# A change to a kernel

A Trainium2 kernel in Tile for eight cores. Each change is traced through the code before it is run; then its result is given, and at the end why.

## The inputs

From the reference program:

~~~python
kernel_name = 'mk_macaron_d1_jaxref_r8_32f7de'
~~~

The reference program's inputs, by name, type and shape, before any split over the cores:

~~~text
L0_attn_x: bfloat16 [8, 512, 128]
L0_attn_q_w: bfloat16 [128, 128]
L0_attn_q_b: bfloat16 [128]
L0_attn_kv_w: bfloat16 [128, 256]
L0_attn_kv_b: bfloat16 [256]
L0_attn_o_w: bfloat16 [128, 128]
L0_attn_o_b: bfloat16 [128]
L0_ffn_ln_gamma: bfloat16 [128]
L0_ffn_ln_beta: bfloat16 [128]
L0_ffn_abel_w: bfloat16 [128, 128]
L0_ffn_abel_b: bfloat16 [128]
L0_ffn_moe_gate_w: bfloat16 [128, 8]
L0_ffn_moe_gate_b: bfloat16 [8]
L0_ffn_ew1: bfloat16 [8, 128, 256]
L0_ffn_eb1: bfloat16 [8, 256]
L0_ffn_ew2: bfloat16 [8, 256, 128]
L0_ffn_eb2: bfloat16 [8, 128]
L0_ffn_gens: bfloat16 [3, 128, 128]
L0_ffn_gc_w: bfloat16 [256, 1]
L0_ffn_gc_b: bfloat16 [1]
~~~

## The kernel

This version passes the check below.

~~~python
import math
import ml_dtypes
import numpy as np
from concourse import bass, mybir
F32 = mybir.dt.float32
BF = mybir.dt.bfloat16
HF = mybir.dt.float16
AF = mybir.ActivationFunctionType
ALU = mybir.AluOpType
AX = mybir.AxisListType
P = 128
T = 512
NT = 4
NH = 16
HD = 8
E = 8
EPS = 1e-5
SQ = 2
LAT = 0.13
_S177 = math.sqrt(177.0)
X3 = 2.0 / 3.0
X1 = X3 * (1 + _S177) / 88
X2 = X3 * (1 + _S177) / 352
X4 = (-271 + 29 * _S177) / (315 * X3)
X5 = 11 * (-1 + _S177) / (1260 * X3)
X6 = 11 * (-9 + _S177) / (5040 * X3)
X7 = (89 - _S177) / (5040 * X3 * X3)
Y2 = (857 - 58 * _S177) / 630
def input_shard_spec():
    return {"L0_attn_x": (("core_a", "core_b", "hbm"), None, None)}
class K:
    pass
def _consts():
    k = np.arange(P)
    ca = np.zeros((P, 2 * P), np.float16)
    ca[:, 0:P] = np.eye(P)
    ca[:, P:] = k[:, None] <= k[None, :]
    t = np.arange(T)
    cb = np.zeros((19, 3, 512), np.float32)
    cb[0:3, 0] = np.stack([np.ones(T), (t // 16) * 16, t % 16])
    for i in range(16):
        cb[3 + i, 0] = (t % 256) // 16 == i
    slope = np.arange(1, NH + 1) / NH
    cq = cb[:, 1].reshape(19, NH, 32)
    ck = cb[:, 2].reshape(19, NH, 32)
    cq[0, :, 10] = slope
    cq[0, :, 11] = slope
    cq[1, :, 8] = -1
    cq[2, :, 9] = -1
    ck[0, :, 8] = slope
    ck[0, :, 9] = slope
    ck[1, :, 10] = 1
    ck[2, :, 11] = 1
    for i in range(16):
        cq[3 + i, :, 12 + i] = 1
        ck[3 + i, :, 12:12 + i] = -30000.0
    return ca, cb.reshape(19, 1536).astype(np.float16)
def kernel(tc, ins, outs):
    with tc.sbuf_pool(name="w", bufs=1) as wp, tc.sbuf_pool(name="act", bufs=1) as ap, \
         tc.sbuf_pool(name="rot", bufs=2) as rp, tc.psum_pool(name="ps", bufs=1) as pp:
        _Kernel(tc, ins, outs, wp, ap, rp, pp).build()
class _Kernel:
    def __init__(self, tc, ins, outs, wp, ap, rp, pp):
        self.tc, self.nc, self.out = tc, tc.nc, outs[0]
        self.I = {k[3:]: v for k, v in ins.items()}
        self.wp, self.ap, self.rp, self.pp = wp, ap, rp, pp
        self.ev, self.parked, self.now, self.sn, self.pf = {}, {}, 0.0, 0, 0.55e-3
    def m(self, shape, dt, name):
        return self.pp.tile(shape, dt, name=name, tag="m", bufs=4)
    def s(self, shape, dt, name):
        return self.pp.tile(shape, dt, name=name, tag="s", bufs=2)
    def fire(self, name):
        self.ev[name] = self.now
        for st in self.parked.pop(name, []):
            st[0] = max(st[0], self.now)
            self.live.append(st)
    def spawn(self, g, bias=0.0):
        self.feed([self.now, bias + self.bias, self.count, g, None])
        self.count += 1
    def feed(self, st):
        while True:
            keep = self.now, self.bias
            self.now, self.bias = st[0], st[1]
            v = next(st[3], None)
            self.now, self.bias = keep
            if v is None:
                return
            if isinstance(v, str):
                if v not in self.ev:
                    self.parked.setdefault(v, []).append(st)
                    st[4] = None
                    return
                st[0] = max(st[0], self.ev[v])
            elif isinstance(v, tuple):
                st[4] = v
                self.live.append(st)
                return
            else:
                st[0] += v
    def run(self, stages):
        self.live, self.count, self.bias, free = [], 0, 0.0, {}
        for t, bias, g in stages:
            self.now = t
            self.spawn(g, bias)
        while self.live:
            go = lambda st: max(st[0], free.get(st[4][0], 0.0)) if st[4] else st[0]
            st = min(self.live, key=lambda st: (go(st) + st[1], st[2]))
            self.live.remove(st)
            if st[4]:
                eng, dur = st[4]
                free[eng] = go(st) + dur
                st[0] = free[eng] + LAT
            self.feed(st)
        assert not self.parked, list(self.parked)
    def pe(self, cols):
        return ("P", cols * self.pf)
    def sslot(self):
        self.sn += 1
        if self.sn > 2:
            yield "s%d" % (self.sn - 2)
    def gelu(self, **kw):
        self.nc.scalar.activation(func=AF.Gelu, **kw)
    def exp(self, **kw):
        self.nc.scalar.activation(func=AF.Exp, **kw)
    def loads(self):
        nc, I, wp = self.nc, self.I, self.wp
        row = lambda a: a.rearrange("(o p) -> o p", o=1)
        ca_np, cb_np = _consts()
        wt = lambda shape, name, dt=BF: wp.tile(shape, dt, name=name)
        self.x = x = self.ap.tile([P, 2, 2, P], BF, name="x")
        xr = I["attn_x"][0].rearrange("(h p t) c -> p h t c", h=2, t=2)
        ca = wt([P, 2 * P], "ca", HF)
        self.ew1, self.ew2 = ew1, ew2 = wt([P, E, 2 * P], "ew1"), wt([P, E, 2, P], "ew2")
        self.brow = brow = wt([1, 3 * P + 32], "brow")
        gw, gens = wt([P, E], "gw"), wt([P, 3, P], "gens")
        self.gcab, self.gcb = gcab, gcb = wt([P, P], "gcab"), wt([P, 1], "gcb")
        self.eb2, self.abw = eb2, abw = wt([E, P], "eb2"), wt([P, P], "abw")
        rows, erow = wt([4, P], "rows"), wt([E, P, 2], "erow")
        self.warm = warm = wp.tile([P, 1], F32, name="warm")
        nc.vector.memset(warm[:], 0.0)
        nc.scalar.activation(out=warm[:], in_=warm[:], func=AF.Gelu)
        self.dum = wt([P, P], "dum")
        nc.vector.memset(self.dum[:], 0.0)
        self.ones = ones = wp.tile([1, P], BF, name="ones")
        nc.vector.memset(ones[:], 1.0)
        self.mhalf = wp.tile([P, NT], F32, name="mhalf")
        nc.vector.memset(self.mhalf[:], -0.5)
        idx = nc.vector.partition_id() % 3
        w1 = lambda a, b: nc.sync.dma_start(out=ew1[:, a:b], in_=I["ffn_ew1"][a:b].rearrange("e p h -> p e h"))
        w2 = lambda a, b: nc.sync.dma_start(out=ew2[:, a:b], in_=I["ffn_ew2"][a:b].rearrange("e (p c) d -> p e c d", c=2))
        nc.sync.dma_start(out=x[:, 0], in_=xr[:, 0])
        nc.sync.dma_start(out=ca[:], in_=nc.inline_tensor(ca_np, "ca_c")[:, :])
        nc.sync.dma_start(out=gens[:], in_=I["ffn_gens"].rearrange("n p c -> p n c"))
        nc.sync.dma_start(out=x[:, 1], in_=xr[:, 1])
        nc.gpsimd.dma_start(out=rows[0:1, :], in_=row(I["ffn_ln_gamma"]))
        nc.gpsimd.dma_start(out=rows[1:2, :], in_=row(I["ffn_ln_beta"]))
        nc.gpsimd.dma_start(out=rows[2:4, :], in_=I["ffn_gc_w"].rearrange("(c p) o -> (c o) p", p=P))
        self.gbb = gbb = wt([P, E], "gbb")
        nc.gpsimd.dma_start(out=gbb[:], in_=row(I["ffn_moe_gate_b"]).broadcast_to([P, E]))
        nc.sync.dma_start(out=erow[:], in_=I["ffn_eb1"].rearrange("e (p c) -> e p c", c=2))
        w1(0, 2)
        nc.sync.dma_start(out=gw[:], in_=I["ffn_moe_gate_w"][:, :])
        w2(0, 2)
        w1(2, 4)
        nc.sync.dma_start(out=eb2[:], in_=I["ffn_eb2"][:, :])
        w2(2, 4)
        w1(4, 8)
        w2(4, 8)
        sd = nc.sync.dma_start
        sd(out=abw[:], in_=I["ffn_abel_w"][:, :])
        sd(out=brow[:, 0:P], in_=row(I["ffn_abel_b"]))
        sd(out=gcab[:], in_=I["ffn_gc_w"][0:P].rearrange("p o -> o p").broadcast_to([P, P]))
        sd(out=gcb[:], in_=row(I["ffn_gc_b"]).broadcast_to([P, 1]))
        self.qw, self.kvw, self.ow = qw, kvw, ow = wt([P, P], "qw"), wt([P, 2 * P], "kvw"), wt([P, P], "ow")
        self.cb, self.qbr = cb, qbr = wt([19, 3, 512], "cb", HF), wt([1, 2, P], "qbr")
        sd(out=qw[:], in_=I["attn_q_w"][:, :])
        sd(out=kvw[:], in_=I["attn_kv_w"][:, :])
        sd(out=cb[:].rearrange("p a b -> p (a b)"), in_=nc.inline_tensor(cb_np, "cb_c")[:, :])
        sd(out=qbr[:, 0, :], in_=row(I["attn_q_b"]))
        sd(out=qbr[:, 1, :], in_=row(I["attn_kv_b"][0:P]))
        sd(out=brow[:, P + 32:2 * P + 32], in_=row(I["attn_kv_b"][P:2 * P]))
        sd(out=ow[:], in_=I["attn_o_w"][:, :])
        sd(out=brow[:, 2 * P + 32:3 * P + 32], in_=row(I["attn_o_b"]))
        self.identb = ca[:, 0:P]
        self.idx, self.gens = idx, gens
        self.ident = wp.tile([P, P], F32, name="ident")
        nc.scalar.copy(out=self.ident[:], in_=self.identb)
        self.cols = wp.tile([P, 20], F32, name="cols")
        self.gw32 = wp.tile([P, E], F32, name="gw32")
        self.tri = wp.tile([P, P], BF, name="tri")
        self.erow, self.rows, self.gw, self.ca = erow, rows, gw, ca
        self.Rb = wp.tile([P, P + 1], HF, name="Rb")
    def cols_stage(self):
        nc = self.nc
        yield self.pe(200)
        ct = self.m([P, 20], F32, "ct")
        for c in range(2):
            nc.tensor.matmul(ct[:, 8 * c:8 * c + 8], lhsT=self.erow[:, :, c], rhs=self.identb[0:E, 0:E], start=True, stop=True)
        nc.tensor.matmul(ct[:, 16:20], lhsT=self.rows[:], rhs=self.identb[0:4, 0:4], start=True, stop=True)
        yield "A", 0.17
        nc.scalar.copy(out=self.cols[:], in_=ct[:])
        nc.scalar.copy(out=self.gw32[:], in_=self.gw[:])
        self.fire("cols")
    def attn_consts(self):
        nc, wp = self.nc, self.wp
        yield "G", 0.23
        nc.gpsimd.tensor_copy(out=self.tri[:], in_=self.ca[:, P:2 * P])
        sc = 1.0 / math.sqrt(HD)
        self.qwp = wp.tile([P, NH, 32], HF, name="qwp")
        self.kwp = wp.tile([P, NH, 32], HF, name="kwp")
        self.vaug = self.ap.tile([P, NT, NH, 16], HF, name="vaug")
        yield "G", 0.455
        nc.gpsimd.memset(self.qwp[:], 0.0)
        yield "G", 0.455
        nc.gpsimd.memset(self.kwp[:], 0.0)
        yield "G", 0.88
        nc.gpsimd.memset(self.vaug[:], 1.0)
        yield 3.0
        hd = lambda a: a.rearrange("p (h d) -> p h d", d=HD)
        self.crhs = self.cb[:, 0, :]
        self.cq = self.cb[:, 1, :].rearrange("p (h d) -> p h d", d=32)
        self.ck = self.cb[:, 2, :].rearrange("p (h d) -> p h d", d=32)
        yield "G", 0.257
        nc.gpsimd.tensor_scalar(out=self.qwp[:, :, 0:HD], in0=hd(self.qw[:]), scalar1=sc, scalar2=0.0, op0=ALU.mult, op1=ALU.add)
        yield "G", 0.23
        nc.gpsimd.tensor_copy(out=self.kwp[:, :, 0:HD], in_=hd(self.kvw[:, 0:P]))
        yield "G", 0.49
        nc.gpsimd.tensor_scalar(out=self.cq[0:1, :, 0:HD], in0=hd(self.qbr[:, 0, :]), scalar1=sc, scalar2=0.0, op0=ALU.mult, op1=ALU.add)
        nc.gpsimd.tensor_copy(out=self.ck[0:1, :, 0:HD], in_=hd(self.qbr[:, 1, :]))
        self.fire("consts")
    def attn_rows(self):
        nc = self.nc
        self.cqk = self.ap.tile([P, 4, 2, T], HF, name="cqk")
        yield "consts"
        yield "eF"
        def evac(g, i, ps):
            yield "A", 0.478
            nc.scalar.copy(out=self.cqk[:, g, i, :], in_=ps[:])
            self.fire("cqk%d_%d" % (g, i))
        for g in range(4):
            for i, c_ in enumerate((self.cq, self.ck)):
                if g > 0:
                    yield "cqk%d_%d" % (g - 1, i)
                yield self.pe(T)
                ps = self.m([P, T], F32, "cps")
                nc.tensor.matmul(ps[:], lhsT=c_[:, 4 * g:4 * g + 4, :].rearrange("p a b -> p (a b)"), rhs=self.crhs, start=True, stop=True)
                self.spawn(evac(g, i, ps), 0.2)
    def expm(self):
        nc, wp, tc = self.nc, self.wp, self.tc
        t2 = lambda n: wp.tile([P, 2, P], F32, name=n)
        stt = nc.vector.scalar_tensor_tensor
        g, rA, tA, l0 = t2("g32"), t2("ex_rA"), t2("ex_tA"), t2("ex_l0")
        u, a2, l, r, t0 = t2("ex_u"), t2("ex_a2"), t2("ex_l"), t2("ex_r"), t2("ex_t")
        yield "V", 0.135
        nc.vector.tensor_scalar(out=g[:, 0, :], in0=self.gens[:, bass.ds(self.idx, 1), :].rearrange("p o c -> p (o c)"),
                                scalar1=2.0 ** -SQ, scalar2=None, op0=ALU.mult)
        yield "P", 0.21
        tp = self.m([P, P], F32, "ext")
        nc.tensor.transpose(tp[:], g[:, 0, :], self.ident[:])
        yield "A", 0.16
        nc.scalar.copy(out=g[:, 1, :], in_=tp[:])
        self.fire("ex_g")
        def prod(l, r):
            ps = self.m([P, 2, P], F32, "exps")
            nc.tensor.matmul(ps[:, 0, :], lhsT=l[:, 1, :], rhs=r[:, 0, :], start=True, stop=True)
            nc.tensor.matmul(ps[:, 1, :], lhsT=r[:, 0, :], rhs=l[:, 1, :], start=True, stop=True)
            return ps
        def low():
            yield "G", 0.257
            i4 = wp.tile([P, P], F32, name="ex_i4")
            nc.gpsimd.tensor_scalar(out=i4[:], in0=self.ident[:], scalar1=X4, scalar2=0.0, op0=ALU.mult, op1=ALU.add)
            yield "G", 0.363
            nc.gpsimd.tensor_scalar(out=rA[:], in0=g[:], scalar1=X5, scalar2=0.0, op0=ALU.mult, op1=ALU.add)
            yield "G", 0.82
            for k in range(2):
                nc.gpsimd.tensor_tensor(out=rA[:, k, :], in0=rA[:, k, :], in1=i4[:], op=ALU.add)
            self.fire("ex_rA0")
            yield "G", 0.82
            for k in range(2):
                nc.gpsimd.tensor_tensor(out=tA[:, k, :], in0=g[:, k, :], in1=self.ident[:], op=ALU.add)
            yield "ex_a2"
            yield "V", 0.335
            stt(out=tA[:], in0=a2[:], scalar=Y2, in1=tA[:], op0=ALU.mult, op1=ALU.add)
            self.fire("ex_tA")
        def square(a2p):
            yield "A", 0.264
            nc.scalar.copy(out=a2[:], in_=a2p[:])
            self.fire("ex_a2")
            yield "G", 0.363
            nc.gpsimd.tensor_scalar(out=l0[:], in0=a2[:], scalar1=X3, scalar2=0.0, op0=ALU.mult, op1=ALU.add)
            yield "ex_rA0"
            yield "V", 0.335
            stt(out=rA[:], in0=a2[:], scalar=X6, in1=rA[:], op0=ALU.mult, op1=ALU.add)
            self.fire("ex_rA")
        self.spawn(low())
        yield "P", 0.6
        a2p = prod(g, g)
        self.spawn(square(a2p))
        yield "V", 0.335
        stt(out=u[:], in0=a2p[:], scalar=X2 / X1, in1=g[:], op0=ALU.mult, op1=ALU.add)
        yield "ex_a2"
        yield "P", 0.53
        a4p = prod(a2, u)
        yield "ex_rA"
        yield "V", 0.67
        stt(out=l[:], in0=a4p[:], scalar=X1, in1=l0[:], op0=ALU.mult, op1=ALU.add)
        stt(out=r[:], in0=a4p[:], scalar=X7 * X1, in1=rA[:], op0=ALU.mult, op1=ALU.add)
        yield "P", 0.53
        a8p = prod(l, r)
        yield "ex_tA"
        yield "V", 0.335
        nc.vector.tensor_tensor(out=t0[:], in0=a8p[:], in1=tA[:], op=ALU.add)
        cur = t0
        for s_ in range(SQ - 1):
            yield "P", 0.53
            ps = prod(cur, cur)
            yield "V", 0.331
            cur = t2("ex_s%d" % s_)
            nc.vector.tensor_copy(out=cur[:], in_=ps[:])
        yield "P", 0.53
        ps = prod(cur, cur)
        yield "V", 0.2
        send = wp.tile([P, P], F32, name="ex_send")
        nc.vector.tensor_copy(out=send[:], in_=ps[:, bass.ds((2 - self.idx) // 2, 1), :].rearrange("p o c -> p (o c)"))
        yield "G", 0.1
        allE = wp.tile([P, 8, P], F32, name="allE")
        with tc.collective(replica_groups=[list(range(8))], shared_outs=[allE[:]], sems=1) as cc:
            (recv,) = cc.sems
            cc.remote_dma_broadcast_einops(allE[:], send[:], remote_sem=recv, repeat="R p f -> S p R f")
            cc.wait_inc(recv, 16, acquire=[allE[:]])
        yield 4.6
        yield "P", 0.27
        vps = self.m([P, P], F32, "vps")
        nc.tensor.matmul(vps[:], lhsT=allE[:, 1, :], rhs=allE[:, 0, :], start=True, stop=True)
        yield "V", 0.2
        v = wp.tile([P, P], F32, name="ex_v")
        nc.vector.tensor_copy(out=v[:], in_=vps[:])
        yield "P", 0.53
        rps = self.m([P, 2, P], F32, "rps")
        nc.tensor.matmul(rps[:, 1, :], lhsT=allE[:, 2, :], rhs=v[:], start=True, stop=True)
        nc.tensor.matmul(rps[:, 0, :], lhsT=v[:], rhs=allE[:, 2, :], start=True, stop=True)
        yield "V", 0.2
        rT = wp.tile([P, P], F32, name="rT")
        nc.vector.tensor_copy(out=rT[:], in_=rps[:, 1, :])
        yield "P", 0.14
        rg = self.m([P, 1], F32, "rg")
        nc.tensor.matmul(rg[:], lhsT=rT[:], rhs=self.cols[:, 19:20], start=True, stop=True)
        yield "A", 0.16
        nc.scalar.copy(out=self.Rb[:, 0:P], in_=rps[:, 0, :])
        yield "V", 0.07
        nc.vector.tensor_copy(out=self.Rb[:, P:P + 1], in_=rg[:])
        self.fire("R")
    def stats(self, xin):
        nc = self.nc
        mv = self.rp.tile([P, 2, 2], F32, name="mv", bufs=4)
        st = self.rp.tile([P, 2, 6], F32, name="st", bufs=3)
        for t in range(2):
            nc.vector.bn_stats(out=st[:, t, :], in_=xin[:, t, :])
        for t in range(2):
            nc.vector.bn_aggr(out=mv[:, t, :], in_=st[:, t, :])
        return mv
    def rsqrt_affine(self, mv, a, b, name):
        nc = self.nc
        v = self.rp.tile([P, 2], F32, name="v_" + name)
        r = self.rp.tile([P, 2], F32, name="r_" + name)
        nc.vector.tensor_scalar(out=v[:], in0=mv[:, :, 1], scalar1=a, scalar2=b, op0=ALU.mult, op1=ALU.add)
        yield "G", 0.68
        nc.gpsimd.tensor_tensor(out=r[:], in0=v[:], in1=self.mhalf[:, 0:2], op=ALU.pow)
        return r
    def ffn_tiles(self, nt, n):
        ap = self.ap
        F = K()
        F.nt, F.n = nt, n
        F.xnT = ap.tile([P, nt, P], HF, name="xnT" + n)
        F.xnf = ap.tile([P, nt, P], F32, name="xnf" + n)
        F.w = ap.tile([P, nt, E], F32, name="wgt" + n)
        F.wb = ap.tile([P, nt, E], HF, name="wb" + n)
        F.base = ap.tile([P, nt, P], F32, name="base" + n)
        F.ab = ap.tile([P, nt, P], HF, name="ab" + n)
        F.agl = ap.tile([P, nt], F32, name="agl" + n)
        F.ms = ap.tile([P, nt, P], HF, name="ms" + n)
        return F
    def ffn_norm(self, F, xin, t0, ev):
        nc, rp = self.nc, self.rp
        n = F.n + str(t0)
        yield "V", 0.85
        mv = self.stats(xin)
        rr = yield from self.rsqrt_affine(mv, 1.0 + EPS, EPS * EPS, "rr")
        yield "V", 0.512
        z = rp.tile([P, 2, P], F32, name="zf")
        for t in range(2):
            nc.vector.tensor_scalar(out=z[:, t, :], in0=xin[:, t, :], scalar1=mv[:, t, 0:1], scalar2=rr[:, t:t + 1],
                                    op0=ALU.subtract, op1=ALU.mult)
        self.spawn(self.ffn_base(F, xin, t0, mv), 0.25)
        yield self.pe(700)
        zt = self.m([P, 2, P], F32, "zt")
        for t in range(2):
            nc.tensor.transpose(zt[:, t, :], z[:, t, :], self.ident[:])
        yield "cols"
        g, b = self.cols[:, 16:17], self.cols[:, 17:18]
        xnT, xnf = F.xnT[:, t0:t0 + 2], F.xnf[:, t0:t0 + 2]
        def half():
            if F.nt == 4:
                yield "A", 0.451
                nc.scalar.activation(out=xnT, in_=zt[:], func=AF.Identity, scale=g, bias=b)
            else:
                yield "V", 0.452
                nc.vector.tensor_scalar(out=xnT, in0=zt[:], scalar1=g, scalar2=b, op0=ALU.mult, op1=ALU.add)
            self.fire("xnT" + n)
        self.spawn(half())
        yield "V", 0.452
        nc.vector.tensor_scalar(out=xnf, in0=zt[:], scalar1=g, scalar2=b, op0=ALU.mult, op1=ALU.add)
        self.fire("xnf" + n)
    def ffn_base(self, F, xin, t0, mv):
        nc, rp = self.nc, self.rp
        yield "V", 0.07
        r = yield from self.rsqrt_affine(mv, 1.0, EPS, "r")
        ca = rp.tile([P, 2], F32, name="ca_")
        cb = rp.tile([P, 2], F32, name="cb_")
        yield "G", 0.65
        nc.gpsimd.tensor_scalar(out=ca[:], in0=r[:], scalar1=0.5, scalar2=1.0, op0=ALU.mult, op1=ALU.add)
        nc.gpsimd.tensor_tensor(out=cb[:], in0=r[:], in1=mv[:, :, 0], op=ALU.mult)
        nc.gpsimd.tensor_scalar(out=cb[:], in0=cb[:], scalar1=-0.5, scalar2=0.0, op0=ALU.mult, op1=ALU.add)
        for t in range(2):
            yield "G", 0.42
            nc.gpsimd.tensor_scalar(out=F.base[:, t0 + t, :], in0=xin[:, t, :], scalar1=ca[:, t:t + 1], scalar2=cb[:, t:t + 1],
                                    op0=ALU.mult, op1=ALU.add)
        self.fire("base%s%d" % (F.n, t0))
    def ffn_gate(self, F):
        nc, rp, nt = self.nc, self.rp, F.nt
        lg = None
        for h in range(nt // 2):
            yield "xnf%s%d" % (F.n, 2 * h)
            for t in range(2 * h, 2 * h + 2):
                yield self.pe(300 if nt == 4 else 500)
                if lg is None:
                    lg = self.m([P, nt, E], F32, "lg")
                nc.tensor.matmul(lg[:, t, :], lhsT=F.xnf[:, t, :], rhs=self.gw32[:], start=True, stop=True)
        yield "V", 0.1 + 0.077 * nt + 0.3
        l = rp.tile([P, nt, E], F32, name="l%d" % nt)
        nc.vector.tensor_tensor(out=l[:], in0=lg[:], in1=self.gbb[:].unsqueeze(1).to_broadcast([P, nt, E]), op=ALU.add)
        m8 = rp.tile([P, nt, 8], F32, name="m8%d" % nt)
        for t in range(nt):
            nc.vector.max(out=m8[:, t, :], in_=l[:, t, :])
        th = rp.tile([P, nt], F32, name="th%d" % nt)
        w2 = rp.tile([P, nt], F32, name="w2%d" % nt)
        nc.vector.tensor_tensor(out=th[:], in0=m8[:, :, 0], in1=m8[:, :, 1], op=ALU.subtract)
        yield "A", 0.1
        nc.scalar.activation(out=th[:], in_=th[:], func=AF.Tanh, scale=0.5)
        yield "V", 0.85
        w = F.w
        wa = rp.tile([P, nt, E], F32, name="wa%d" % nt)
        bc = lambda a: a.to_broadcast([P, nt, E])
        tt = nc.vector.tensor_tensor
        tt(out=wa[:], in0=l[:], in1=bc(m8[:, :, 0:1]), op=ALU.is_ge)
        tt(out=w[:], in0=l[:], in1=bc(m8[:, :, 1:2]), op=ALU.is_ge)
        nc.vector.tensor_scalar(out=w2[:], in0=th[:], scalar1=-0.5, scalar2=0.5, op0=ALU.mult, op1=ALU.add)
        tt(out=wa[:], in0=wa[:], in1=bc(th[:].unsqueeze(2)), op=ALU.mult)
        tt(out=w[:], in0=w[:], in1=bc(w2[:].unsqueeze(2)), op=ALU.mult)
        tt(out=w[:], in0=w[:], in1=wa[:], op=ALU.add)
        nc.vector.tensor_copy(out=F.wb[:], in_=w[:])
        self.fire("w" + F.n)
        if nt == 2:
            yield "start" + F.n
        yield self.pe(128 * nt)
        wt = self.m([E, nt, P], HF, "wt")
        for t in range(nt):
            nc.tensor.transpose(wt[:, t, :], F.wb[:, t, :], self.identb)
        yield "V", 0.08 + 0.063 * nt
        wT = rp.tile([E, nt, P], HF, name="wT%d" % nt)
        nc.vector.tensor_copy(out=wT[:], in_=wt[:])
        yield self.pe(128 * nt)
        F.mt = self.m([P, nt, P], F32, "mt")
        nc.tensor.matmul(F.mt[:].rearrange("p t c -> p (t c)"), lhsT=self.eb2[:], rhs=wT[:].rearrange("p t c -> p (t c)"),
                         start=True, stop=False)
        self.fire("mt" + F.n)
    def ffn_experts(self, F, after):
        nc, rp, nt, n = self.nc, self.rp, F.nt, F.n
        K_ = 4 // nt
        U = E // K_
        W = nt * P
        for h in range(nt // 2):
            yield "xnT%s%d" % (n, 2 * h)
        if after:
            yield after
        xn = F.xnT[:].rearrange("p t c -> p (t c)")
        F.p, F.folds = {}, 0
        for u in list(range(3)) + ["abel"] + list(range(3, U)):
            yield from self.sslot()
            s_ev = "s%d" % self.sn
            if u == "abel":
                yield self.pe(2 * W)
                abp = self.s([P, nt, P], F32, "abp")
                self.bias_rows(abp, 0, nt)
                for t in range(nt):
                    nc.tensor.matmul(abp[:, t, :], lhsT=F.xnT[:, t, :], rhs=self.abw[:], start=False, stop=t == nt - 1)
                self.spawn(self.ffn_abel(F, abp, s_ev))
                continue
            yield self.pe(2 * K_ * W)
            hp = self.s([P, K_, 2, W], F32, "hp")
            for k in range(K_):
                e = K_ * u + k
                for c in range(2):
                    nc.tensor.matmul(hp[:, k, c, :], lhsT=self.ew1[:, e, :].rearrange("p (j c) -> p c j", c=2)[:, c, :], rhs=xn,
                                     start=True, stop=True)
            self.spawn(self.ffn_unit(F, u, hp, s_ev))
            if u == 0:
                self.fire("start" + n)
        self.fire("e" + n)
    def ffn_unit(self, F, u, hp, s_ev):
        nc, rp, nt, n = self.nc, self.rp, F.nt, F.n
        K_ = 4 // nt
        U = E // K_
        yield "A", 2 * K_ * (0.145 + 0.107 * nt)
        h = rp.tile([P, K_, 2, nt * P], HF, name="h", bufs=6)
        for k in range(K_):
            e = K_ * u + k
            for c in range(2):
                self.gelu(out=h[:, k, c, :], in_=hp[:, k, c, :], bias=self.cols[:, 8 * c + e:8 * c + e + 1])
        self.fire(s_ev)
        if n == "F" and u == U - 1:
            yield "A", 1.4
            self.exp(out=self.warm[:], in_=self.warm[:])
        yield self.pe(1024)
        eo = self.m([P, K_, nt, P], F32, "eo")
        for k in range(K_):
            for t in range(nt):
                for c in range(2):
                    nc.tensor.matmul(eo[:, k, t, :], lhsT=h[:, k, c, t * P:(t + 1) * P], rhs=self.ew2[:, K_ * u + k, c, :],
                                     start=(c == 0), stop=(c == 1))
        yield "w" + n
        yield "V", 0.602
        p = rp.tile([P, K_, nt, P], HF, name="p", bufs=8)
        wv = F.w[:, :, K_ * u:K_ * u + K_].rearrange("p t e -> p e t").unsqueeze(3).to_broadcast([P, K_, nt, P])
        nc.vector.tensor_tensor(out=p[:], in0=eo[:], in1=wv, op=ALU.mult)
        F.p[u] = p
        self.fire("p%s%d" % (n, u))
        if u < U - 2:
            if u % 2 == 0:
                return
            yield "p%s%d" % (n, u - 1)
            yield "G", 1.105
            acc = rp.tile([P, K_, nt, P], HF, name="acc")
            nc.gpsimd.tensor_tensor(out=acc[:], in0=F.p[u - 1][:], in1=p[:], op=ALU.add)
            p = acc
        yield "mt" + n
        yield self.pe(512)
        F.folds += 1
        last = F.folds == (U - 2) // 2 + 2
        for k in range(K_):
            for t in range(nt):
                nc.tensor.matmul(F.mt[:, t, :], lhsT=p[:, k, t, :], rhs=self.identb, start=False,
                                 stop=(last and k == K_ - 1 and t == nt - 1))
        if last:
            for h in range(nt // 2):
                yield "A", 0.27
                nc.scalar.copy(out=F.ms[:, 2 * h:2 * h + 2], in_=F.mt[:, 2 * h:2 * h + 2])
                self.fire("ms%s%d" % (n, 2 * h))
    def ffn_abel(self, F, abp, s_ev):
        nc, rp, nt = self.nc, self.rp, F.nt
        yield "A", 0.05 + 0.107 * nt
        self.gelu(out=F.ab[:], in_=abp[:])
        self.fire(s_ev)
        yield "G", 0.1 + 0.26 * nt
        tmp = rp.tile([P, nt, P], F32, name="tmp%d" % nt, bufs=1)
        nc.gpsimd.tensor_tensor(out=tmp[:], in0=F.ab[:], in1=self.gcab[:].unsqueeze(1).to_broadcast([P, nt, P]), op=ALU.mult)
        yield "V", 0.25 + 0.134 * nt
        nc.vector.tensor_reduce(out=F.agl[:], in_=tmp[:], axis=AX.X, op=ALU.add)
        nc.vector.tensor_scalar(out=F.agl[:], in0=F.agl[:], scalar1=self.gcb[:], scalar2=0.5, op0=ALU.add, op1=ALU.mult)
        self.fire("agl" + F.n)
    def ffn_tail(self, F, t0, xout, done):
        nc, rp = self.nc, self.rp
        yield "R"
        yield "ms%s%d" % (F.n, t0)
        yield self.pe(258)
        mo = self.m([P, 2, P + 1], F32, "mo")
        for t in range(2):
            nc.tensor.matmul(mo[:, t, :], lhsT=F.ms[:, t0 + t, :], rhs=self.Rb[:], start=True, stop=True)
        gl = rp.tile([P, 2], F32, name="gl")
        gm = rp.tile([P, 2], F32, name="gm")
        ga = rp.tile([P, 2], F32, name="ga")
        yield "agl" + F.n
        yield "base%s%d" % (F.n, t0)
        yield "A", 0.29
        for t in range(2):
            nc.scalar.activation(out=gl[:, t:t + 1], in_=mo[:, t, P:P + 1], func=AF.Tanh, scale=0.5, bias=F.agl[:, t0 + t:t0 + t + 1])
        yield "V", 0.73
        nc.vector.tensor_scalar(out=ga[:], in0=gl[:], scalar1=-0.25, scalar2=0.25, op0=ALU.mult, op1=ALU.add)
        nc.vector.tensor_scalar(out=gm[:], in0=gl[:], scalar1=0.25, scalar2=0.25, op0=ALU.mult, op1=ALU.add)
        for t in range(2):
            base = F.base[:, t0 + t, :]
            nc.vector.scalar_tensor_tensor(out=base, in0=F.ab[:, t0 + t, :], scalar=ga[:, t:t + 1], in1=base,
                                           op0=ALU.mult, op1=ALU.add)
        yield "V", 0.53
        for t in range(2):
            nc.vector.scalar_tensor_tensor(out=xout[:, t, :], in0=mo[:, t, 0:P], scalar=gm[:, t:t + 1], in1=F.base[:, t0 + t, :],
                                           op0=ALU.mult, op1=ALU.add)
        self.fire(done)
    def attn_pre(self, xin, hf, ev):
        nc, rp, ap = self.nc, self.rp, self.ap
        yield ev
        yield "V", 0.85
        mv = self.stats(xin)
        r = yield from self.rsqrt_affine(mv, 1.0, EPS, "ra")
        yield "V", 0.512
        z = rp.tile([P, 2, P], HF, name="za")
        for t in range(2):
            nc.vector.tensor_scalar(out=z[:, t, :], in0=xin[:, t, :], scalar1=mv[:, t, 0:1], scalar2=r[:, t:t + 1],
                                    op0=ALU.subtract, op1=ALU.mult)
        yield "P", 0.3
        zt = self.m([P, 2, P], HF, "zta")
        for t in range(2):
            nc.tensor.transpose(zt[:, t, :], z[:, t, :], self.identb)
        yield "V", 0.331
        xT = rp.tile([P, 2 * P], HF, name="xT")
        nc.vector.tensor_copy(out=xT[:].rearrange("c (p t) -> c t p", t=2), in_=zt[:])
        xT_time = self.now
        self.pf = 0.84e-3
        def evac(g, qk):
            yield "cqk%d_0" % g
            yield "cqk%d_1" % g
            yield "V", 0.602
            qkt = ap.tile([P, 2, 256], HF, name="qkt%d_%d" % (g, hf))
            nc.vector.tensor_tensor(out=qkt[:], in0=qk[:], in1=self.cqk[:, g, :, hf * 256:hf * 256 + 256], op=ALU.add)
            self.qk[hf].append(qkt)
            self.fire("qk%d_%d" % (g, hf))
        def values(vp):
            out, in_ = self.vaug[:, 2 * hf:2 * hf + 2, :, 0:HD], vp[:].rearrange("p t (h d) -> p t h d", d=HD)
            if hf == 0:
                yield "A", 0.264
                nc.scalar.copy(out=out, in_=in_)
            else:
                yield "V", 0.331
                nc.vector.tensor_copy(out=out, in_=in_)
            self.fire("v%d" % hf)
        for g in range(4):
            if g > 1:
                yield "qk%d_%d" % (g - 2, hf)
            yield self.pe(512)
            qk = self.m([P, 2, 256], F32, "qk")
            for i, w_ in enumerate((self.qwp, self.kwp)):
                nc.tensor.matmul(qk[:, i, :], lhsT=w_[:, 4 * g:4 * g + 4, :].rearrange("p a b -> p (a b)"), rhs=xT[:], start=True, stop=True)
            self.spawn(evac(g, qk))
            if g == 0:
                yield self.pe(700)
                vp = self.m([P, 2, P], F32, "vp")
                self.bias_rows(vp, P + 32, 2)
                for t in range(2):
                    nc.tensor.matmul(vp[:, t, :], lhsT=xT[:, t * P:(t + 1) * P], rhs=self.kvw[:, P:2 * P], start=False, stop=t == 1)
                self.spawn(values(vp))
    def attn_core(self):
        nc, rp = self.nc, self.rp
        chunks = [(hf, hp, kh) for hf in range(2) for hp in range(NH // 2) for kh in range(hf + 1)]
        loc, done = {}, [0, 0]
        def pv(hf, hp):
            for jj in range(2):
                h = 2 * hp + jj
                for qi in range(2):
                    last = 2 * hf + qi
                    for i in range(last + 1):
                        tl, off = loc[hf, hp, i]
                        o = off + qi * P
                        nc.tensor.matmul(self.yp[hf][:, h, qi, 0:9], lhsT=tl[:, jj, o:o + P], rhs=self.vaug[:, i, h, 0:9],
                                         start=(i == 0), stop=(i == last))
        def chunk(n, sp, s_ev):
            hf, hp, kh = chunks[n]
            diag = kh == hf
            w = 384 if diag else 512
            yield "A", 0.691 if diag else 0.904
            pt = rp.tile([P, 2, T], BF, name="pt", bufs=10)
            self.exp(out=pt[:, :, 0:w], in_=sp[:, :, 0:w])
            self.fire(s_ev)
            for kk in range(2):
                loc[hf, hp, 2 * kh + kk] = (pt, 256 * kk - (P * kk if diag else 0))
            if n == len(chunks) - 1:
                self.pf = 0.55e-3
                self.fire("c1")
            if not diag:
                return
            d = pt[:].rearrange("p j (k q) -> p j k q", k=2)[:, :, :, 0:P]
            pool = hf == 0 and hp % 2 == 0
            yield ("G", 1.107) if pool else ("V", 0.335)
            (nc.gpsimd if pool else nc.vector).tensor_tensor(
                out=d, in0=d, in1=self.tri[:].unsqueeze(1).unsqueeze(1).to_broadcast([P, 2, 2, P]), op=ALU.mult)
            yield "v%d" % hf
            yield "P", 0.25 if hf == 0 else 0.47
            if done[hf] == 0:
                self.yp[hf] = self.m([P, NH, 2, 16], F32, "yp")
            done[hf] += 1
            pv(hf, hp)
            if done[hf] == NH // 2:
                self.fire("y%d" % hf)
        for n, (hf, hp, kh) in enumerate(chunks):
            g, j0 = hp // 2, 2 * (hp % 2)
            diag = kh == hf
            K_ = 28 if diag else 12
            yield "qk%d_%d" % (g, hf)
            yield from self.sslot()
            s_ev = "s%d" % self.sn
            yield "P", 0.43 if diag else 0.53
            sp = self.s([P, 2, T], F32, "sp")
            for kk in range(2):
                q0 = P * kk if diag else 0
                for jj in range(2):
                    r = 32 * (j0 + jj)
                    nc.tensor.matmul(sp[:, jj, 256 * kk:256 * kk + 256 - q0], lhsT=self.qk[kh][g][r:r + K_, 1, kk * P:(kk + 1) * P],
                                     rhs=self.qk[hf][g][r:r + K_, 0, q0:256], start=True, stop=True)
            self.spawn(chunk(n, sp, s_ev))
    def attn_post(self, hf, xin, xout, done):
        nc, rp = self.nc, self.rp
        yield "y%d" % hf
        yp = self.yp[hf]
        yield "V", 0.8
        rs = rp.tile([P, NH, 2], F32, name="rs")
        nc.vector.reciprocal(out=rs[:], in_=yp[:, :, :, 8])
        yn = rp.tile([P, 2, NH, HD], HF, name="yn")
        for t in range(2):
            nc.vector.tensor_tensor(out=yn[:, t], in0=yp[:, :, t, 0:HD], in1=rs[:, :, t:t + 1].to_broadcast([P, NH, HD]), op=ALU.mult)
        yield "P", 0.25
        yt = self.m([P, 2, P], HF, "yt")
        for t in range(2):
            nc.tensor.transpose(yt[:, t, :], yn[:, t].rearrange("p h d -> p (h d)"), self.identb)
        yield "V", 0.2
        yT = rp.tile([P, 2 * P], HF, name="yT")
        nc.vector.tensor_copy(out=yT[:], in_=yt[:].rearrange("p t c -> p (t c)"))
        yield "P", 0.53
        op_ = self.m([P, 2, P], F32, "op_")
        self.bias_rows(op_, 2 * P + 32, 2)
        yv = yT[:].rearrange("c (p t) -> c t p", t=2)
        for t in range(2):
            nc.tensor.matmul(op_[:, t, :], lhsT=yv[:, t, :], rhs=self.ow[:], start=False, stop=t == 1)
        yield "V", 0.335
        nc.vector.tensor_tensor(out=xout, in0=op_[:], in1=xin, op=ALU.add)
        self.fire(done)
    def gather(self, xo, hf, ev):
        nc, tc = self.nc, self.tc
        yield ev
        yield "G", 0.1
        every = self.ap.tile([P, 8, 2 * P], BF, name="every%d" % hf)
        with tc.collective(replica_groups=[list(range(8))], shared_outs=[every[:]], sems=1) as cc:
            (recv,) = cc.sems
            cc.remote_dma_broadcast_einops(every[:], xo[:].rearrange("p t c -> p (t c)"), remote_sem=recv, repeat="R p f -> S p R f")
            cc.wait_inc(recv, 16, acquire=[every[:]])
        o = self.out[:, hf * 256:hf * 256 + 256, :].rearrange("r (p t) c -> p r (t c)", t=2)
        for q in range(2):
            nc.sync.dma_start(out=o[:, 4 * q:4 * q + 4], in_=every[:, 4 * q:4 * q + 4])
    def build(self):
        with self.tc.manual_schedule():
            self.plan()
    def bias_rows(self, ps, o, nt):
        self.nc.tensor.matmul(ps[:], lhsT=self.ones[:], rhs=self.brow[:, o:o + P].unsqueeze(1).to_broadcast([1, nt, P]),
                              start=True, stop=False)
    def dummy(self, since, until):
        if since:
            yield since
        d = self.m([P, P], F32, "dump")
        while until not in self.ev:
            yield "P", 0.43 if self.now < 5.2 else 0.24
            for _ in range(4):
                self.nc.tensor.matmul(d[:], lhsT=self.dum[:], rhs=self.dum[:], start=True, stop=True)
    def plan(self):
        ap = self.ap
        self.qk, self.yp = [[], []], {}
        self.loads()
        x0 = self.x
        x1 = [ap.tile([P, 2, P], F32, name="x1_%d" % h) for h in range(2)]
        x2 = [ap.tile([P, 2, P], F32, name="x2_%d" % h) for h in range(2)]
        xo = [ap.tile([P, 2, P], BF, name="xo_%d" % h) for h in range(2)]
        F, GA, GB = self.ffn_tiles(4, "F"), self.ffn_tiles(2, "A"), self.ffn_tiles(2, "B")
        G = (GA, GB)
        def second(h):
            yield "x2_%d" % h
            yield from self.ffn_norm(G[h], x2[h], 0, None)
        st = [(2.4 + 1.4 * h, 0.0, self.ffn_norm(F, x0[:, h], 2 * h, None)) for h in range(2)]
        st += [(3.4, 0.0, self.expm()), (4.9, 0.0, self.cols_stage()), (0.0, 0.0, self.ffn_experts(F, None)), (0.0, 0.0, self.ffn_gate(F)),
               (7.0, 0.5, self.attn_consts()), (0.0, 0.3, self.attn_rows())]
        for h in range(2):
            st += [(0.0, 0.4 * h, self.ffn_tail(F, 2 * h, x1[h], "x1_%d" % h)),
                   (0.0, 0.0 * h, self.attn_pre(x1[h], h, "x1_%d" % h))]
        st += [(0.0, 0.0, self.attn_core())]
        for h in range(2):
            st += [(0.0, 0.0 * h, self.attn_post(h, x1[h][:], x2[h][:], "x2_%d" % h)),
                   (0.0, 0.0 * h, second(h)),
                   (0.0, 0.0 * h, self.ffn_gate(G[h])),
                   (0.0, 0.0, self.ffn_experts(G[h], "c1" if h == 0 else "eA")),
                   (0.0, 0.0, self.ffn_tail(G[h], 0, xo[h], "xo%d" % h)),
                   (0.0, 0.0, self.gather(xo[h], h, "xo%d" % h))]
        st += [(0.4, 0.1, self.dummy(None, "startF"))]
        self.run(st)
~~~

## The check

Each version is built for the chip and then run in the instruction-level simulator with its race detector on. The run must end, and the outputs must be finite and agree with the reference within bounds. A version can fail by a data race, a semaphore race, a deadlock, NaN or inf, wrong values, a read of memory that it has not written, or a refusal by the build. The simulator fills memory that was never written with NaN and refuses most reads of bytes that still belong to an earlier tile. Tile gives a tile its slot at its first write; tiles of one tag take their slots in the order in which the code first writes them, while other ready work may be reordered; a deadlock over slots is found when the kernel is built. The race detector takes semaphore waits and drains, with what follows from them, as order. Queue order serves between TensorE's matmuls and transposes, except in the row-tile case below; on another engine it does not order a compute instruction's write after an earlier compute instruction's read, whatever the distance. It also counts as data races, when nothing orders them, two engines on one PSUM bank and 32-partition quadrant, reads included; two matmuls from different row tiles of one tiling mode into one bank and quadrant; and two Pool instructions in which different Q7 cores both read or both write the same 16 partitions, the cores being counted from each operand's start partition. A wait on an engine's compute instruction covers its earlier compute instructions. Most reads of SBUF or PSUM bytes last written under another tensor's name are refused, padding included.

## Change 1, to the kernel above

~~~diff
--- before.py
+++ after.py
@@ -779,9 +779,9 @@
                    (0.0, 0.0 * h, self.attn_pre(x1[h], h, "x1_%d" % h))]
         st += [(0.0, 0.0, self.attn_core())]
         for h in range(2):
-            st += [(0.0, 0.0 * h, self.attn_post(h, x1[h][:], x2[h][:], "x2_%d" % h)),
-                   (0.0, 0.0 * h, second(h)),
-                   (0.0, 0.0 * h, self.ffn_gate(G[h])),
+            st += [(0.0, -0.5 * h, self.attn_post(h, x1[h][:], x2[h][:], "x2_%d" % h)),
+                   (0.0, -0.5 * h, second(h)),
+                   (0.0, -0.5 * h, self.ffn_gate(G[h])),
                    (0.0, 0.0, self.ffn_experts(G[h], "c1" if h == 0 else "eA")),
                    (0.0, 0.0, self.ffn_tail(G[h], 0, xo[h], "xo%d" % h)),
                    (0.0, 0.0, self.gather(xo[h], h, "xo%d" % h))]
~~~

### Trace

1. The diff has one hunk, in `plan`. Line 1 gives `attn_post(1)` bias -0.5, line 2 gives `second(1)` bias -0.5, and line 3 gives `ffn_gate(GB)` bias -0.5; for h=0 the value is -0.0. No shape, index, DMA or semaphore changes. Only emission order can move. The tags touched through that order are PSUM "m" (4 slots: `yp`, `yt`, `op_`, `zt`, `lg`, `wt`, `mt`, `eo`, `mo`), PSUM "s" (2), and the rotating SBUF tiles of `rp`.

2. How does a bias act? `run` picks the minimum of `go(st) + st[1]`, then does `free[eng] = go(st) + dur` and `st[0] = free[eng] + LAT`. The bias enters the key but not the clock. A task is therefore emitted up to 0.5 ahead of rivals with earlier starts. `spawn` adds `self.bias`, so `ffn_base` of B carries -0.25 and `half` carries -0.5.

3. Can a consumer be emitted before its producer? Each stage resumes only after its own earlier yield, and named events hold the cross-stage links: `yield "y%d" % hf`, `yield "x2_%d" % h`, `yield "xnf%s%d"`, `yield "start" + F.n`. A parked stage is not in `live`, so no bias can pick it. The x2 write by `attn_post` comes before `self.fire(done)`, and B's `stats` reads it after. Closed: first writes still come before reads under every name.

4. Is a static read of unplaced state at risk? `second(1)` uses `G[1]` tiles, which only the B stages touch. `self.yp[1]` is set in `attn_core` before "y1" fires. That closes.

5. Does the "m" pool overfill? The pool is not modelled in `run`, so live tiles must be counted by hand. Take "c1" as time 0 with `pf` 0.55e-3. `hp` u0 of A runs P 0 to 0.56, and "startA" fires at 0.69. The last `pv` runs to 1.03, so "y1" fires at about 1.16. `wt` A is at P 1.03. The post V step (0.8) runs 1.16 to 1.96 and releases `yp`.

6. `yt` has go 2.09 and key 1.59, so it is emitted before gate A's `wT` copy (key 1.96). Live at that point: `wt` A and `yt`, two tiles. The copy follows at once and does not need `yt`. `op_` (go 2.80, key 2.30) passes `mt` A (key 2.34), and its V reader at key 2.96 releases it before `mt` A is emitted at 3.33.

7. Middle trip: `mt` A is held for folds. `eo` u0 goes out near 4.04, and its V read has key 4.78. `eo` u1 goes out near 4.88. B's `z` (go 5.72, key 5.22) precedes u1's V read. `eo` u2 has key 5.73, tied with `hp` u3, which goes first. Then `zt` of B has key 5.86. Live: `mt` A, `eo` u1, `zt`. That is three, one below `bufs=4`.

8. Is a fifth written before one is freed? Next in key order is the V step of `ffn_base` of B (key 6.11), ahead of u1's V read at 6.23, so no slot is released there. `xnf` (key 6.38) and `half` then pass u1's and u2's V reads and release `zt`. `lg` of B is emitted with `mt` A, `eo` u1 and `eo` u2 live, four in all. Its V reader follows at key about 7.8. A cycle would need a fifth tile whose reader is queued on VectorE ahead of the releasing read; these estimated times give four and no more, with little spare.

9. Last trips: `if nt == 2: yield "start" + F.n` keeps `wt` and `mt` of B parked until `hp` u0 of B is emitted, after "eA". So the bias cannot open `mt` B early. Then live are `mt` A, `mt` B and one or two `eo`, whose arrivals are about 1.4 apart because of the gelu time on A. `mo` follows `ms`, which has already read `mt`.

10. Tag "s": do its tiles reorder? Only `attn_core` and `ffn_experts` write it, each gated by `sslot`. Neither bias changed, so two slots stay enough.

11. `rp` tiles: `mv` has 4 slots, and `z`, `v_`, `r_`, `ca_` have 2. Half 0's users ran during the half-1 attention, so B's writes meet finished readers, and `l2`, `m82` have one slot each for A and B. `wB` fires sooner, so `p` (8) and `h` (6) fare no worse.

12. PSUM collisions: one tile per bank, since "m" tiles are at most 2 KiB. The Trainium skill says two engines on one bank and quadrant collide; Tile's waits serialise reuse, and the accumulation group of `mt` keeps its own bank as before.

13. Weighing: no data order breaks. The riskiest access is `zt` of B taking the third "m" slot, released by `xnf` and `half`. A slot deadlock is the only remaining doubt, since the times are estimates; a pass is expected.

Verdict before the run: it passes the check (chance of passing: 75 in 100).

### Result

The version deadlocked.

~~~text
concourse.bass_interp.DeadlockException: Deadlock detected!
Tile wt_1322 (needed by I-1323, InstMatmult from kernel.py::468) is waiting for a slot of tag 'm' of pool 'ps' (bufs=4); all of that tag's slots are held by eo_1228, eo_1263, eo_1303, mt_1191.
If the tiles on a line above must be live at the same time, raise bufs= for their tag or give some of them another tag.
Core 0, ins I-1324, InstMatmult from kernel.py::468 deadlocked waiting for instruction I-1323, InstMatmult from kernel.py::468 to start in instruction I-1324
Core 0, ins I-1326, InstTensorCopy from kernel.py::471 deadlocked waiting for instruction I-1323, InstMatmult from kernel.py::468 to complete in instruction I-1326
Core 0, ins I-1326, InstTensorCopy from kernel.py::471 deadlocked waiting for instruction I-1324, InstMatmult from kernel.py::468 to complete in instruction I-1326
Core 0, ins I-1328, InstMatmult from kernel.py::474 deadlocked waiting for instruction I-1326, InstTensorCopy from kernel.py::471 to complete in instruction I-1328
Core 0, ins I-1328, InstMatmult from kernel.py::474 deadlocked waiting for instruction I-1324, InstMatmult from kernel.py::468 to start in instruction I-1328
Core 0, ins I-1328, InstMatmult from kernel.py::474 deadlocked waiting for instruction I-1323, InstMatmult from kernel.py::468 to start in instruction I-1328
Core 0, ins I-1335, InstTensorTensor from kernel.py::535 deadlocked waiting for instruction I-1326, InstTensorCopy from kernel.py::471 to start in instruction I-1335
Core 0, ins I-1337, InstMatmult from kernel.py::504 deadlocked waiting for instruction I-1328, InstMatmult from kernel.py::474 to start in instruction I-1337
Core 0, ins I-1338, InstMatmult from kernel.py::504 deadlocked waiting for instruction I-1337, InstMatmult from kernel.py::504 to start in instruction I-1338
Core 0, ins I-1339, InstMatmult from kernel.py::504 deadlocked waiting for instruction I-1337, InstMat
~~~

## Trying a fix

The cut message says wt_1322 (line 468) finds all four "m" slots held by mt_1191 and three eo tiles. Its copy I-1326 (line 471) waits for it, and the product I-1335 (line 535), the kind of read that frees an eo, is queued behind that copy on VectorE. This is likely gate B holding A's mt. The gate line's -0.5 sets it off: if the weights end on V at t, wt may start at t+0.13 and its copy at t+0.40. The copy's key is t-0.10, below key t of a ready eo read; unbiased, that read goes first. The logits and weights overtake reads likewise. A repair can put an eo read before the copy. Resetting only the gate's bias does so and keeps attn_post and second early; five slots would exceed the eight banks.

~~~diff
--- before.py
+++ after.py
@@ -782,5 +782,5 @@
             st += [(0.0, -0.5 * h, self.attn_post(h, x1[h][:], x2[h][:], "x2_%d" % h)),
                    (0.0, -0.5 * h, second(h)),
-                   (0.0, -0.5 * h, self.ffn_gate(G[h])),
+                   (0.0, 0.0 * h, self.ffn_gate(G[h])),
                    (0.0, 0.0, self.ffn_experts(G[h], "c1" if h == 0 else "eA")),
                    (0.0, 0.0, self.ffn_tail(G[h], 0, xo[h], "xo%d" % h)),
~~~

Reads ready at the end of the weights now have the smaller key, and B's reads parked on wB resume at t+0.13, still before the copy at t+0.40, so wt gets a slot. yt, op_ and zt keep their bias, but the failing build placed them. The remaining risk is that the later gate lets B's eo tiles pile up beside mt, or that another tile meets four held slots, since the order comes from estimates. Chance of passing: 82 in 100.

The patched version passed the check.

The run confirms that resetting the gate's bias alone removes the slot deadlock, with `attn_post(1)` and `second(1)` kept at -0.5; the patched version was not run on a chip. It cures the fault for the check and adds no wait. It gives up the early start of B's gate. The protection is still emission order, not a count of slots: a wait on "msA0" before `wt` of B is another place, untested.

## Why change 1 failed

The deciding rule is in the message and the code: tag "m" has `bufs=4`, and a slot comes back only after its tile's last access, for an `eo` its read. An `eo` is freed by its multiply on VectorE, so, with all four slots held as in the message, one of those multiplies has to be emitted before the `wT` copy. Nothing in `run` counts slots. Before the change, zero bias gave a ready multiply the smaller key, so only emission order protected these lines.

On a chip. The build stops while the instructions are being ordered, so no program exists and nothing reaches a chip.

The trace in hindsight. Step 9 went wrong. It counted "`mt` A, `mt` B and one or two `eo`", left `wt` of B out of the count, and took "arrivals are about 1.4 apart" as enough for each `eo` to be read in time. How late the multiply could be emitted was not checked.

Step 2 had the needed fact: the bias lets a stage go up to 0.5 ahead. `ffn_gate(GB)` carries it into `yield self.pe(128 * nt)` before `wt` and into the VectorE step before the `wT` copy. `ffn_unit` emits its `eo` matmuls before it yields for VectorE, so unread `eo` tiles can pile up.

Step 8 saw the danger in the right form, a fifth tile whose reader is queued ahead of the releasing read, but closed it on rough times and followed the tiles no further than `lg`. Step 13 named `zt`, not `wt`, as the riskiest tile. The patched version passes with the biases that bring `zt` forward still in place. The order of emission is fixed by the code, so working it out exactly as far as `wt` of B would have shown the deadlock.

To carry over. When a bias changes emission order among stages sharing a PSUM tag, count the live tiles at every first write to the end of the schedule. Where all slots are held, check that some slot's releasing read is queued behind neither the new tile's write nor its readers, directly or through another engine. Estimated gaps are no bound where the scheduler does not count slots.
